# Two graph attention layers, then a mixture of feed-forward experts

A Trainium2 kernel in raw Bass, and a series of changes to it. Each change is traced through the code, then its result is given.

Edges are processed in batches of eight steps, ten batches to an iteration. SP loads place rows, GpSimd gathers node rows into a ring, ScalarE exponentiates scores, VectorE builds one-hots, scores and weighted rows, and TensorE multiplies one-hots with rows into PSUM, whose results VectorE adds to per-node sums. In the second layer the queues of SP, ScalarE, VectorE and TensorE interleave these edge steps with the stages of a feed-forward mixture that works on groups of four node tiles and a last single tile, at positions fixed by `step_of`. Each engine runs its own instruction stream, and semaphores such as `s_oht`, `s_admp`, `s_wt`, `s_add`, `s_log` and `s_bop` order the engines against each other. A wait in one queue therefore holds every later edge step and stage of that queue.

## The inputs

The reference program's inputs, by name, type and shape:

~~~text
x: float32 [6250, 256]
src: int32 [106250]
dst: int32 [106250]
L0_gnn_W1: float32 [256, 256]
L0_gnn_a_src1: float32 [4, 64]
L0_gnn_a_dst1: float32 [4, 64]
L0_gnn_b1: float32 [256]
L0_gnn_W2: float32 [256, 256]
L0_gnn_a_src2: float32 [1, 256]
L0_gnn_a_dst2: float32 [1, 256]
L0_gnn_b2: float32 [256]
L0_ffn_Wr: float32 [256, 8]
L0_ffn_br: float32 [8]
L0_ffn_W1: float32 [8, 256, 256]
L0_ffn_b1: float32 [8, 256]
L0_ffn_g1: float32 [8, 256]
L0_ffn_be1: float32 [8, 256]
L0_ffn_m1: float32 [8, 256]
L0_ffn_v1: float32 [8, 256]
L0_ffn_W2: float32 [8, 256, 256]
L0_ffn_b2: float32 [8, 256]
L0_ffn_g2: float32 [8, 256]
L0_ffn_be2: float32 [8, 256]
L0_ffn_m2: float32 [8, 256]
L0_ffn_v2: float32 [8, 256]
L0_ffn_Wo: float32 [8, 256, 256]
L0_ffn_bo: float32 [8, 256]
~~~

## The kernel

This version passes the check below. Parts that the changes do not touch are left out, as marked.

~~~python
from contextlib import ExitStack
import numpy as np
import concourse.bass as bass
from concourse import mybir
F32 = mybir.dt.float32
F32R = mybir.dt.float32r
BF16 = mybir.dt.bfloat16
I32 = mybir.dt.int32
ALU = mybir.AluOpType
ACT = mybir.ActivationFunctionType
AX = mybir.AxisListType
P = 128
LN_EPS = 1e-5
BN_EPS = 1e-3
SLOPE = 0.2
BATCH = 8
UNIT = 4
BODY = 80
RING = 40
RING2 = 20
PARTS = 3
GT = 4
SUM_TILES = 16
def build_program(nc, x, src, dst, gnn, ffn, out):
    N, F = x.shape
    E = src.shape[0]
    NT = -(-N // P)
    LAST = N - (NT - 1) * P
    ET = -(-E // P)
    EG = -(-ET // P)
    STEPS = -(-(ET + NT - 1) // BODY) * BODY
    ITERS = STEPS // BODY
    NB = BODY // BATCH
    RB = RING // BATCH
    KC = F // P
    HEADS = [gnn[0]["a_src"].shape[0], gnn[1]["a_src"].shape[0]]
    HMAX = max(HEADS)
    ROW = F + 2 * HMAX
    X = ffn["Wr"].shape[1]
    TB = 7
    assert NT % TB == 0 and N == (NT - 1) * P + LAST and KC == 2
    SC = STEPS // 2
    SG = -(-STEPS // P)
    rows_dram = [nc.dram_tensor(f"node_rows_{l}", [NT * P, F + 2 * H], F32, kind="Internal").ap()
                 for l, H in enumerate(HEADS)]
    place_dram = nc.dram_tensor("edge_places", [STEPS, P], BF16, kind="Internal").ap()
    with ExitStack() as whole:
        def sb(name, shape, dt=F32):
            return whole.enter_context(nc.sbuf_tensor(name, shape, dt))
        ps = whole.enter_context(nc.psum_tensor("ps", [P, 8, 512], F32))
# ... lines 51 to 62 left out
        with ExitStack() as first:
            acc = first.enter_context(nc.sbuf_tensor("acc", [P, NT, ROW], F32))
            w_aug = first.enter_context(nc.sbuf_tensor("w_aug", [P, 2, KC, F + 2 * HMAX], F32))
# ... lines 66 to 70 left out
def prepare(nc, g):
    P_, E, ET, EG, STEPS, SC, SG, NT, F, KC, HMAX, HEADS = (
# ... lines 73 to 75 left out
    TABLE = 2 * STEPS // BATCH
# ... lines 77 to 80 left out
    with ExitStack() as ctx:
        def sb(name, shape, dt=F32):
            return ctx.enter_context(nc.sbuf_tensor(name, shape, dt))
        def sem(name):
            return ctx.enter_context(nc.semaphore(name))
# ... lines 86 to 171 left out
            def then(ins):
                done[0] += 1
                ins.then_inc(s_v, 1)
                dve.wait_ge(s_v, done[0])
# ... lines 176 to 271 left out
def transform(nc, g, layer):
    N, F, NT, LAST, KC, ROW, TB, HMAX = (g[k] for k in ("N", "F", "NT", "LAST", "KC", "ROW", "TB", "HMAX"))
    H = g["HEADS"][layer]
    C = F // H
    ps, ident, acc, bias_rows, w_aug, scores = (g[k] for k in ("ps", "ident", "acc", "bias_rows", "w_aug", "scores"))
    x, rows_dram = g["x"], g["rows_dram"][layer]
    with ExitStack() as ctx:
        def sb(name, shape, dt=F32):
            return ctx.enter_context(nc.sbuf_tensor(f"{name}{layer}", shape, dt))
        def sem(name):
            return ctx.enter_context(nc.semaphore(f"{name}{layer}"))
# ... lines 283 to 310 left out
        R = NT // TB
        tail_rows = LAST
        @block.sync
        def _(sp):
            if layer == 0:
                def load(i, last=False):
                    for j in range(TB):
                        sp.wait_ge(s_xn, i * TB + j + 1)
                        if last and j == TB - 1:
                            sp.dma_start(inp[0:tail_rows, j, :], x[(NT - 1) * P:N, :]).then_inc(s_in[j], 16)
                        else:
                            sp.dma_start(inp[:, j, :], x[bass.ds((i * TB + j) * P, P), :]).then_inc(s_in[j], 16)
                with sp.Fori(0, R - 1) as i:
                    load(i)
                load(R - 1, last=True)
        @block.gpsimd
        def _(pool):
            def store(i):
                pool.wait_ge(s_row, (i + 1) * TB)
                pool.wait_ge(s_sco, (i + 1) * TB)
                nc.gpsimd.tensor_copy(acc[:, bass.ds(i * TB, TB), F + H:F + 2 * H],
                                      scores[:, bass.ds(i * TB, TB), 0:H]).then_inc(s_asco, 1)
                pool.wait_ge(s_asco, i + 1)
                pool.dma_start(rows_dram.rearrange("(n p) c -> p n c", p=P)[:, bass.ds(i * TB, TB), :],
                               acc[:, bass.ds(i * TB, TB), 0:F + 2 * H]).then_inc(s_store, 16)
# ... lines 336 to 366 left out
            def tile_products(i, j):
                n = i * TB + j
                dve.wait_ge(s_tr, n + 1)
                nc.vector.tensor_copy(xT[:, j % 2, :, :],
                                      ps[:, j % 2, 0:KC * P].rearrange("p (k q) -> p k q", k=KC)).then_inc(s_xT, 1)
                dve.wait_ge(s_mm, n + 1)
                nc.vector.tensor_copy(scores[:, bass.ds(n, 1), 0:2 * H],
                                      ps[:, 4 + j % 2, 0:2 * H].unsqueeze(1)).then_inc(s_sco, 1)
# ... lines 375 to 424 left out
            def transposes(i, j):
                pe.wait_ge(s_xn, TB + i * TB + j + 1)
                for k in range(KC):
                    mm = nc.tensor.transpose(ps[:, j % 2, k * P:(k + 1) * P], xn[:, j, k * P:(k + 1) * P], ident[:, :])
                mm.then_inc(s_tr, 1)
            def product(i, j):
                pe.wait_ge(s_xT, i * TB + j + 1)
                for k in range(KC):
                    nc.tensor.matmul(ps[:, 2 + j % 2, 0:F], xT[:, j % 2, k, :],
                                     w_aug[:, layer, k, 0:F], start=k == 0, stop=k == KC - 1)
                for k in range(KC):
                    mm = nc.tensor.matmul(ps[:, 4 + j % 2, 0:2 * H], xT[:, j % 2, k, :],
                                          w_aug[:, layer, k, F:F + 2 * H], start=k == 0, stop=k == KC - 1)
                mm.then_inc(s_mm, 1)
# ... lines 439 to 444 left out
def guards(nc, g, layer, sb, sem):
    NT, HMAX = g["NT"], g["HMAX"]
    H = g["HEADS"][layer]
    M = 2 * H
# ... lines 449 to 460 left out
    def on_gpsimd(pool):
        pool.wait_ge(s_top_p, 1)
        nc.gpsimd.partition_all_reduce(top[:, :], top_p[:, :], P, bass.bass_isa.ReduceOp.max).then_inc(s_top, 1)
    def on_scalar(act):
        act.wait_ge(s_self, 1)
        nc.scalar.activation(self_w[:, :, :], self_e[:, :, :], ACT.Exp).then_inc(s_selfw, 1)
    def on_vector(dve):
        done = [0]
        def then(ins):
            done[0] += 1
            ins.then_inc(s_c, 1)
            dve.wait_ge(s_c, done[0])
# ... lines 473 to 493 left out
def edge_parts(nc, g, layer, sb, sem, table, s_table, sums, ring_slots, node_of):
    F, NT, ITERS = g["F"], g["NT"], g["ITERS"]
    H = g["HEADS"][layer]
    W = F + H
    ROW = F + 2 * H
    M = 2 * H
    NB = BODY // BATCH
    RU = ring_slots // UNIT
    NU = BODY // UNIT
    BU = BATCH // UNIT
    GROUP = BODY // 2
    GB = GROUP // BATCH
# ... lines 506 to 510 left out
    LASTB = ITERS * NB - 1
# ... lines 512 to 529 left out
    s_admp = sem("adm_product_ready")
    s_adm = sem("adm_summed")
    s_e = sem("score_chain")
    s_scores = sem("scores_ready")
    s_w = sem("weights_ready")
    s_oh = sem("onehot_ready")
    s_wt = sem("weighted")
    s_prod = sem("products_ready")
    s_add = sem("sums_added")
    s_rows_free = sem("place_rows_free")
    s_zero = sem("zeros_set")
    def slots_of(unit):
        return ring[:, unit % RU * UNIT:(unit % RU + 1) * UNIT, :]
    class Parts:
        sums_added = s_add
        @staticmethod
        def sync_batch(sp, i, jb):
            b = i * NB + jb
            sp.wait_ge(s_rows_free, b + 1)
            sp.sem_inc(s_sp_turn, 1)
            rows = g["place_dram"][bass.ds(b * BATCH, BATCH), :].rearrange("s p -> (s p)")
            sp.dma_start(onehot_t[:, jb % 2, :], rows.partition_broadcast(P)).then_inc(s_prow[jb % 2], 16)
# ... lines 552 to 566 left out
        def scalar_start(act):
            nc.scalar.activation(idx[:, 0, :], edge_src[:, 0:GROUP], ACT.Copy).then_inc(s_idx, 1)
        @staticmethod
        def scalar_batch(act, i, jb):
            nj = (jb + 1) % NB
            b1 = i * NB + jb + 1
            if H == 1:
                nc.scalar.activation(place_now[:, nj % 2, :], edge_place[:, bass.ds(b1 * BATCH, BATCH)], ACT.Copy)
            act.wait_ge(s_scores, b1 + 1)
            nc.scalar.activation(weight[:, nj % 2, :, :], e_less[:, nj % 2, :, :], ACT.Exp).then_inc(s_w, 1)
        @staticmethod
        def scalar_index(act, i, jb, last):
            if jb % GB == 0 and not (last and jb + GB == NB):
                half = jb // GB + 1
                group = i * (NB // GB) + half
                act.wait_ge(s_prod, (group - 1) * (GROUP // UNIT) + RU)
                nc.scalar.activation(idx[:, half % 2, :], edge_src[:, bass.ds(group * GROUP, GROUP)],
                                     ACT.Copy).then_inc(s_idx, 1)
        @staticmethod
        def scalar_first(act):
            if H == 1:
                nc.scalar.activation(place_now[:, 0, :], edge_place[:, 0:BATCH], ACT.Copy)
            act.wait_ge(s_scores, 1)
            nc.scalar.activation(weight[:, 0, :, :], e_less[:, 0, :, :], ACT.Exp).then_inc(s_w, 1)
        @staticmethod
        def vector_start(dve):
            nc.vector.memset(zero_w[:, :], 0.0).then_inc(s_zero, 1)
            nc.vector.memset(zero_r[:, :], 0.0).then_inc(s_zero, 1)
            dve.sem_inc(s_rows_free, 2)
        @staticmethod
        def scores_of(dve, i, jb, stage):
            b = i * NB + jb
            h = jb % 2
            if stage == "node one-hot":
                dve.wait_ge(s_prow[h], (i * (NB // 2) + jb // 2 + 1) * 16)
                nc.vector.tensor_scalar(onehot_t[:, h, :], onehot_t[:, h, :], g["part_iota"][:, 0:1], None,
                                        ALU.is_equal).then_inc(s_oht, 1)
            if stage == "sum":
                dve.wait_ge(s_admp, b + 1)
                dve.sem_inc(s_rows_free, 1)
                nc.vector.tensor_reduce(
                    adm[:, h, :, :],
                    ps[:, 4, 0:BATCH * M * PARTS].rearrange("p (s m q) -> p s m q", s=BATCH, q=PARTS),
                    AX.X, ALU.add).then_inc(s_adm, 1)
                dve.wait_ge(s_adm, b + 1)
                for u in range(BU):
                    unit = jb * BU + u
                    dve.wait_ge(s_gath[unit % RU], (i * (NU // RU) + unit // RU + 1) * 16 * UNIT)
                    ins = nc.vector.tensor_tensor(
                        e_sum[:, h, u * UNIT:(u + 1) * UNIT, :], slots_of(unit)[:, :, F + H:F + 2 * H],
                        adm[:, h, u * UNIT:(u + 1) * UNIT, 0:H], ALU.add)
                ins.then_inc(s_e, 1)
            if stage == "leaky":
                dve.wait_ge(s_e, 2 * b + 1)
                nc.vector.scalar_tensor_tensor(e_leaky[:, h, :, :], e_sum[:, h, :, :], SLOPE, e_sum[:, h, :, :],
                                               ALU.mult, ALU.max).then_inc(s_e, 1)
            if stage == "less guard":
                dve.wait_ge(s_e, 2 * b + 2)
                nc.vector.tensor_tensor(e_less[:, h, :, :], e_leaky[:, h, :, :], adm[:, h, :, H:M], ALU.subtract
                                        ).then_inc(s_scores, 1)
        @staticmethod
        def weigh(dve, i, jb, u):
            b = i * NB + jb
            h = jb % 2
            if u == 0:
                if H > 1:
                    places = edge_place[:, bass.ds(b * BATCH, BATCH)]
                    nc.vector.tensor_tensor(onehot[:, h, :, :],
                                            g["lane"][:, :].unsqueeze(1).to_broadcast([P, BATCH, P]),
                                            places.unsqueeze(2).to_broadcast([P, BATCH, P]), ALU.is_equal
                                            ).then_inc(s_oh, 1)
                dve.wait_ge(s_w, b + 1)
            if H == 1:
                for j in range(u * UNIT, (u + 1) * UNIT):
                    ins = nc.vector.tensor_scalar(onehot[:, h, j, :], g["lane"][:, :],
                                                  place_now[:, h, j:j + 1], weight[:, h, j, :],
                                                  ALU.is_equal, ALU.mult)
            else:
                w_rows = slots_of(jb * BU + u)[:, :, 0:W].rearrange("p s (h c) -> p s h c", h=H)
                ins = nc.vector.tensor_tensor(
                    w_rows, w_rows, weight[:, h, u * UNIT:(u + 1) * UNIT, :].unsqueeze(3).to_broadcast(
                        [P, UNIT, H, W // H]), ALU.mult)
            ins.then_inc(s_wt, 1)
        @staticmethod
        def add_batch(dve, i, jb, which, state):
            b = i * NB + jb
            if which == 0:
                _, state["nodes"] = nc.values_load_multi_w_load_instructions(
                    batch_nodes[:, bass.ds(b * 2, 2)], engines=[dve.engine], min_val=0,
                    max_val=sums.shape[1] - 1,
                    skip_runtime_bounds_check_because="prepare() keeps it to the node tiles")
                dve.wait_ge(s_prod, (b + 1) * BU + RU)
            if not (isinstance(i, int) and b == 0 and which == 0):
                dve.wait_ge(s_add, 2 * b + which)
            tile = sums[:, bass.ds(state["nodes"][which], 1), 0:W].rearrange("p a c -> p (a c)")
            nc.vector.tensor_tensor(tile, ps[:, 2 * (jb % 2) + which, 0:W], tile, ALU.add).then_inc(s_add, 1)
        @staticmethod
        def vector_first(dve):
            for stage in ("node one-hot", "sum", "leaky", "less guard"):
                Parts.scores_of(dve, 0, 0, stage)
            for u in range(BU):
                Parts.weigh(dve, 0, 0, u)
            Parts.scores_of(dve, 0, 1, "node one-hot")
        @staticmethod
        def vector_piece(dve, i, j, last, state):
            jb, piece = j // BATCH, j % BATCH
            if piece in (2, 3) and not (isinstance(i, int) and i == 0 and jb == 0):
                Parts.add_batch(dve, i if jb else i - 1, (jb - 1) % NB, piece - 2, state)
            i1, jb1 = i + (jb + 1) // NB, (jb + 1) % NB
            if not (last and jb == NB - 1):
                if piece == 0:
                    Parts.scores_of(dve, i1, jb1, "sum")
                if piece == 1:
                    Parts.scores_of(dve, i1, jb1, "leaky")
                    Parts.scores_of(dve, i1, jb1, "less guard")
                if piece in (3, 5):
                    Parts.weigh(dve, i1, jb1, piece // 4)
            if piece == 6 and not (last and jb >= NB - 2):
                Parts.scores_of(dve, i + (jb + 2) // NB, (jb + 2) % NB, "node one-hot")
        @staticmethod
        def vector_last(dve, state):
            for which in (0, 1):
                Parts.add_batch(dve, ITERS - 1, NB - 1, which, state)
        @staticmethod
        def tensor_start(pe):
            pe.sem_inc(s_prod, RU)
            pe.wait_ge(s_table, 1)
            pe.wait_ge(s_zero, 2)
        @staticmethod
        def node_products(pe, i, jb):
            b = i * NB + jb
            _, nodes = nc.values_load_multi_w_load_instructions(
                step_node[0:1, bass.ds(b * BATCH, BATCH)], engines=[pe.engine], min_val=0, max_val=NT - 1,
                skip_runtime_bounds_check_because="prepare() keeps it to the node tiles")
            pe.wait_ge(s_oht, b + 1)
            if not isinstance(i, int) or b >= 1:
                pe.wait_ge(s_adm, b)
            for j in range(BATCH):
                mm = nc.tensor.matmul(ps[:, 4, j * M * PARTS:(j + 1) * M * PARTS],
                                      onehot_t[:, jb % 2, j * P:(j + 1) * P],
                                      table[:, bass.ds(nodes[j], 1), 0:M * PARTS].rearrange("p a c -> p (a c)"),
                                      start=True, stop=True)
            mm.then_inc(s_admp, 1)
        @staticmethod
        def tensor_step(pe, i, j, last, state):
            jb, q = j // BATCH, j % BATCH
            b = i * NB + jb
            first_bank = 2 * (jb % 2)
            if q == 0:
                _, state["banks"] = nc.values_load_multi_w_load_instructions(
                    step_bank[0:1, bass.ds(b * BATCH, BATCH)], engines=[pe.engine], min_val=0, max_val=1,
                    skip_runtime_bounds_check_because="a comparison's outcome")
                if not isinstance(i, int) or b >= 2:
                    pe.wait_ge(s_add, 2 * b - 2)
                nc.tensor.matmul(ps[:, first_bank + 1, 0:W], zero_w[:, :], zero_r[:, 0:W], start=True, stop=False,
                                 skip_group_check=True)
                if H > 1:
                    pe.wait_ge(s_oh, b + 1)
                pe.wait_ge(s_wt, (b + 1) * BU)
            bank = ps[:, first_bank, 0:W] if q == 0 else \
                ps[:, bass.ds(state["banks"][q] + first_bank, 1), 0:W].rearrange("p a c -> p (a c)")
            mm = nc.tensor.matmul(bank, onehot[:, jb % 2, q, :], ring[:, (jb * BATCH + q) % ring_slots, 0:W],
                                  start=q == 0, stop=q == BATCH - 1, skip_group_check=True)
            if q % UNIT == UNIT - 1:
                mm.then_inc(s_prod, 1)
            if q == BATCH - 1 and not (last and jb >= NB - 2):
                Parts.node_products(pe, i + (jb + 2) // NB, (jb + 2) % NB)
    return Parts
def first_edges(nc, g):
    F, NT, ITERS, HEADS = g["F"], g["NT"], g["ITERS"], g["HEADS"]
    H = HEADS[0]
    W = F + H
    acc = g["acc"]
    NB = BODY // BATCH
    with ExitStack() as ctx:
        def sb(name, shape, dt=F32):
            return ctx.enter_context(nc.sbuf_tensor(f"{name}0", shape, dt))
        def sem(name):
            return ctx.enter_context(nc.semaphore(f"{name}0"))
# ... lines 746 to 749 left out
        def loop(eng, body):
            body(0, False)
            with eng.Fori(1, ITERS - 1) as i:
                body(i, False)
            body(ITERS - 1, True)
        @block.sync
        def _(sp):
            def body(i, last):
                for jb in range(NB):
                    parts.sync_batch(sp, i, jb)
            loop(sp, body)
        @block.gpsimd
        def _(pool):
            guard_pool(pool)
            def body(i, last):
                for jb in range(NB):
                    parts.gpsimd_batch(pool, i, jb)
            loop(pool, body)
        @block.scalar
        def _(act):
            parts.scalar_start(act)
            guard_act(act)
            parts.scalar_first(act)
            def body(i, last):
                for jb in range(NB):
                    if not (last and jb == NB - 1):
                        parts.scalar_batch(act, i, jb)
                    parts.scalar_index(act, i, jb, last)
            loop(act, body)
        @block.vector
        def _(dve):
            state = {}
            guard_dve(dve)
            parts.vector_start(dve)
# ... lines 784 to 788 left out
            def body(i, last):
                for j in range(BODY):
                    parts.vector_piece(dve, i, j, last, state)
            loop(dve, body)
            parts.vector_last(dve, state)
        @block.tensor
        def _(pe):
            state = {}
            parts.tensor_start(pe)
            parts.node_products(pe, 0, 0)
            parts.node_products(pe, 0, 1)
            def body(i, last):
                for j in range(BODY):
                    parts.tensor_step(pe, i, j, last, state)
            loop(pe, body)
def edges_and_mixture(nc, g):
    N, F, NT, LAST, KC, X, ITERS = (g[k] for k in ("N", "F", "NT", "LAST", "KC", "X", "ITERS"))
    ps, ident, bias_rows = g["ps"], g["ident"], g["bias_rows"]
    ffn, x, out = g["ffn"], g["x"], g["out"]
    rows_dram = g["rows_dram"][1]
    W = F + 1
    NB = BODY // BATCH
    TOK = GT * P
    GROUPS = (NT - 1) // GT
    assert NT - 1 == GROUPS * GT and GROUPS + 1 >= ITERS
    PRE_STEPS = (0, 4, 7, 10, 13, 16, 19, 22, 24)
    PRE = len(PRE_STEPS) - 1
    with ExitStack() as ctx:
        def sb(name, shape, dt=F32):
            return ctx.enter_context(nc.sbuf_tensor(f"m_{name}", shape, dt))
        def sem(name):
            return ctx.enter_context(nc.semaphore(f"m_{name}"))
        w_hi = sb("w_hi", [P, 3, X, KC, F], F32R)
        w_lo = sb("w_lo", [P, 3, X, KC, F], F32R)
        h_hi = sb("h_hi", [P, 2, KC, TOK], F32R)
        h_lo = sb("h_lo", [P, 2, KC, TOK], F32R)
# ... lines 825 to 848 left out
        def xr_half(half, tiles):
            return xr[:, bass.ds(half, 1), 0:tiles, :].rearrange("p a n f -> p (a n) f")
        assert TOK == KC * F
        table, self_w, s_table, guard_pool, guard_act, guard_dve = guards(nc, g, 1, sb, sem)
# ... lines 853 to 871 left out
        CH = 2 * KC * X
        NSM = 2 * 5 * KC * X + 3 + KC - 1
        NW = 3 * X
        def products_of(tiles):
            yield "hidden", 0, 0, 0, 7
            yield "hidden", 0, 0, 1, 5
            for e in range(X):
                yield "hidden", 1, e, 0, 5
                yield "hidden", 1, e, 1, 6
                if e + 1 < X:
                    yield "hidden", 0, e + 1, 0, 7
                    yield "hidden", 0, e + 1, 1, 5
                yield "output", 2, e, 0, 6
                if tiles > 2:
                    yield "output", 2, e, 1, 7
        slots = list(products_of(GT))
        SLOTS = len(slots)
        hidden = [(m, e, c) for kind, m, e, c, _ in slots if kind == "hidden"]
        rank = {k: n for n, k in enumerate(hidden)}
        def step_of(k):
            if k < 0:
                return PRE_STEPS[k + PRE]
            return PRE_STEPS[-1] + (BODY - PRE_STEPS[-1]) * k // SLOTS
        def outputs_before(grp, tiles, e, c):
            return grp * 2 * X + e * (2 if tiles > 2 else 1) + c
        def slots_of_group(tiles):
            return len(list(products_of(tiles)))
        def schedule(eng, edge, ffn_part):
            def iteration(i, edges, group, tiles, last=False):
                for k in range(-PRE, SLOTS if tiles != 1 else slots_of_group(1)):
                    ffn_part(i, group, tiles, k)
                    if edges:
                        for j in range(step_of(k), step_of(k + 1)):
                            edge(i, j, last)
# ... lines 906 to 913 left out
        def _(sp):
# ... lines 915 to 927 left out
            def edge(i, j, last):
                jb = j // BATCH + 2
                if j % BATCH == 0 and not (last and jb >= NB):
                    parts.sync_batch(sp, i + jb // NB, jb % NB)
            def load_group(grp, tiles):
                if tiles == 1:
                    sp.dma_start(xr[0:LAST, GROUPS % 2, 0, :], x[(NT - 1) * P:N, :]).then_inc(s_x, 16)
                    sp.dma_start(own[:, 0:1, :], rows_dram[(NT - 1) * P:NT * P, :].rearrange(
                        "(n p) c -> p n c", p=P)).then_inc(s_own, 16)
                else:
                    sp.dma_start(xr_half(grp % 2, GT), x[bass.ds(grp * TOK, TOK), :].rearrange(
                        "(n p) f -> p n f", p=P)).then_inc(s_x, 16)
                    sp.dma_start(own[:, :, :], rows_dram[bass.ds(grp * TOK, TOK), :].rearrange(
                        "(n p) c -> p n c", p=P)).then_inc(s_own, 16)
# ... lines 942 to 944 left out
            def part(i, grp, tiles, k):
                if grp is None:
                    if k >= 0:
                        n = k // 2
                        if k % 2 or n >= NW:
                            return
                        if n >= 2:
                            sp.wait_ge(s_wlo, n - 1)
                        sp.dma_start(w_raw[:, n % 2, :].rearrange("p (k n) -> p k n", n=F),
                                     ffn[("W1", "W2", "Wo")[n // X]][n % X].rearrange("(k p) n -> p k n", p=P)
                                     ).then_inc(s_raw[n % 2], 16)
                    return
                if k == -PRE:
                    pass
                half = grp % 2
                if k == 4:
                    nxt = grp + 1
                    if tiles == GT:
# ... lines 963 to 965 left out
                        sp.sem_inc(s_sp_turn, 1)
                        load_group(nxt, GT if not isinstance(nxt, int) or nxt < GROUPS else 1)
                if k == slots_of_group(tiles) - 1:
                    sp.wait_ge(s_ya, 1 + grp * GT * X + tiles * X)
                    sp.sem_inc(s_sp_turn, 1)
                    if tiles == 1:
                        sp.dma_start(out[(NT - 1) * P:N, :], xr[0:LAST, GROUPS % 2, 0, :]).then_inc(s_out, 16)
                    else:
                        sp.dma_start(out[bass.ds(grp * TOK, TOK), :].rearrange("(n p) f -> p n f", p=P),
                                     xr_half(half, GT)).then_inc(s_out, 16)
# ... lines 976 to 978 left out
        def _(pool):
            guard_pool(pool)
            def body(i):
                for jb in range(NB):
                    parts.gpsimd_batch(pool, i, jb)
            with pool.Fori(0, ITERS) as i:
                body(i)
        @block.scalar
        def _(act):
# ... lines 988 to 993 left out
            def edge(i, j, last):
                jb, q = j // BATCH, j % BATCH
                if q == 1 and not (last and jb == NB - 1):
                    parts.scalar_batch(act, i, jb)
                if q == 7:
                    parts.scalar_index(act, i, jb, last)
            def part(i, grp, tiles, k):
                if grp is None:
                    if k >= 0:
                        n = k // 2
                        if k % 2 or n >= NW:
                            return
                        act.wait_ge(s_raw[n % 2], 16 * (n // 2 + 1))
                        nc.scalar.activation(w_hi[:, n // X, n % X, :, :].rearrange("p k n -> p (k n)"),
                                             w_raw[:, n % 2, :], ACT.Copy).then_inc(s_whi, 1)
                    return
                T = tiles * P
                if k == -PRE + 2:
                    act.wait_ge(s_st, grp + 1)
                    nc.scalar.activation(rstd[:, 0:tiles, :], mv[:, 0:tiles, 1:2], ACT.Sqrt, bias=eps[:, 0:1]
                                         ).then_inc(s_sq, 1)
                if k == -PRE + 1:
                    act.wait_ge(s_own_free, grp + 1)
                    if tiles == GT:
                        nc.scalar.activation(sums[:, bass.ds((grp % (SUM_TILES // GT)) * GT, GT), :],
                                             eps[:, 2:3].unsqueeze(1).to_broadcast([P, GT, W]), ACT.Copy
                                             ).then_inc(s_zer, 1)
                if k == -PRE + 3:
                    for c in range(KC):
                        act.wait_ge(s_tr, grp * KC + c + 1)
                        nc.scalar.activation(h_f[:, c, 0:T], ps[:, 5 + c, 0:T], ACT.Copy).then_inc(s_xf, 1)
                        nc.scalar.activation(x_hi[:, c, 0:T], ps[:, 5 + c, 0:T], ACT.Copy).then_inc(s_xhi, 1)
                if k == -PRE + 4:
                    act.wait_ge(s_lm, grp + 1)
                    nc.scalar.activation(prob[:, 0:tiles, :], logit[:, 0:tiles, :], ACT.Exp).then_inc(s_ex, 1)
                if k >= 0:
                    kind, m, e, c, bank = list(products_of(tiles))[k]
                    if kind == "output":
                        return
                    r = rank[(m, e, c)]
                    if r < 2:
                        act.wait_ge(s_log, grp + 1)
                        act.wait_ge(s_xlo, grp * KC + KC)
                    else:
                        act.wait_ge(s_hlo, grp * CH + r - 1)
                    act.wait_ge(s_h, grp * CH + r + 1)
# ... lines 1040 to 1047 left out
        def _(dve):
            done = [0]
            state = {}
            def then(ins):
                done[0] += 1
                ins.then_inc(s_bnc, 1)
                dve.wait_ge(s_bnc, done[0])
# ... lines 1055 to 1070 left out
            def edge(i, j, last):
                parts.vector_piece(dve, i, j, last, state)
                if last and j == BODY - 1:
                    parts.vector_last(dve, state)
            def part(i, grp, tiles, k):
                if grp is None:
                    if k >= 0:
                        n = k // 2
                        if k % 2 or n >= NW:
                            return
                        dve.wait_ge(s_whi, n + 1)
                        nc.vector.tensor_tensor(w_lo[:, n // X, n % X, :, :].rearrange("p k n -> p (k n)"),
                                                w_raw[:, n % 2, :],
                                                w_hi[:, n // X, n % X, :, :].rearrange("p k n -> p (k n)").bitcast(F32),
                                                ALU.subtract).then_inc(s_wlo, 1)
                    return
                T = tiles * P
                half = grp % 2
                mine = xr_half(half, tiles)
                def my_tile(q):
                    return xr[:, bass.ds(half, 1), q, :].rearrange("p a f -> p (a f)")
                if k == -PRE:
                    dve.wait_ge(s_x, 16 * grp + 16)
                    dve.wait_ge(s_own, 16 * grp + 16)
# ... lines 1095 to 1097 left out
                    nc.vector.tensor_tensor(mine, mine, bias_rows[:, 1, :].unsqueeze(1).to_broadcast([P, tiles, F]),
                                            ALU.add).then_inc(s_c, 1)
                if k == -PRE + 1:
                    if isinstance(grp, int) and grp >= ITERS - 1:
                        dve.wait_ge(parts.sums_added, 2 * NB * ITERS)
                    else:
                        dve.wait_ge(parts.sums_added, 2 * NB * (grp + 1))
                    dve.wait_ge(s_c, grp * 6 + 1)
# ... lines 1106 to 1124 left out
                    ins.then_inc(s_st, 1)
                if k == -PRE + 2:
                    if tiles == GT:
                        dve.wait_ge(s_zer, grp + 1)
                    dve.wait_ge(s_sq, grp + 1)
                    nc.vector.reciprocal(rstd[:, 0:tiles, :], rstd[:, 0:tiles, :]).then_inc(s_c, 1)
                    dve.wait_ge(s_c, grp * 6 + 6)
                    for q in range(tiles):
                        nc.vector.tensor_scalar(xn[:, q, 0:F], my_tile(q), mv[:, q, 0:1], rstd[:, q, :],
                                                ALU.subtract, ALU.mult).then_inc(s_xn, 1)
                if k == -PRE + 3:
                    for c in range(KC):
                        dve.wait_ge(s_xhi, grp * KC + c + 1)
                        nc.vector.tensor_tensor(x_lo[:, c, 0:T], h_f[:, c, 0:T], x_hi[:, c, 0:T].bitcast(F32),
                                                ALU.subtract).then_inc(s_xlo, 1)
                if k == -PRE + 4:
                    dve.wait_ge(s_log, grp + 1)
                    nc.vector.tensor_tensor(logit[:, 0:tiles, :], ps[:, 7, 0:tiles * X].rearrange("p (n e) -> p n e", e=X),
                                            br[:, :].unsqueeze(1).to_broadcast([P, tiles, X]), ALU.add
                                            ).then_inc(s_r, 1)
                    dve.wait_ge(s_r, grp * 4 + 1)
                    nc.vector.tensor_reduce(lmax[:, 0:tiles, :], logit[:, 0:tiles, :], AX.X, ALU.max).then_inc(s_r, 1)
                    dve.wait_ge(s_r, grp * 4 + 2)
                    nc.vector.tensor_tensor(logit[:, 0:tiles, :], logit[:, 0:tiles, :],
                                            lmax[:, 0:tiles, :].to_broadcast([P, tiles, X]), ALU.subtract
                                            ).then_inc(s_lm, 1)
                if k == -PRE + 5:
                    dve.wait_ge(s_ex, grp + 1)
                    nc.vector.tensor_reduce(lsum[:, 0:tiles, :], prob[:, 0:tiles, :], AX.X, ALU.add).then_inc(s_r, 1)
                    dve.wait_ge(s_r, grp * 4 + 3)
                    nc.vector.reciprocal(lsum[:, 0:tiles, :], lsum[:, 0:tiles, :]).then_inc(s_r, 1)
                    dve.wait_ge(s_r, grp * 4 + 4)
                    nc.vector.tensor_tensor(prob[:, 0:tiles, :], prob[:, 0:tiles, :],
                                            lsum[:, 0:tiles, :].to_broadcast([P, tiles, X]), ALU.mult
                                            ).then_inc(s_pr, 1)
                if k == -PRE + 6:
                    dve.wait_ge(s_pt, grp + 1)
                    nc.vector.tensor_copy(probT[:, 0:tiles, :], ps[0:X, 5, 0:T].rearrange("e (n p) -> e n p", p=P)
                                          ).then_inc(s_ptc, 1)
                if k == -PRE + 7:
                    for q in range(tiles):
                        if q % 2 == 0:
                            dve.wait_ge(s_bop, grp * 2 + q // 2 + 1)
                        nc.vector.tensor_tensor(my_tile(q), ps[:, 7 - q // 2, (q % 2) * F:(q % 2 + 1) * F],
                                                my_tile(q), ALU.add).then_inc(s_yin, 1)
                if k >= 0:
                    kind, m, e, c, bank = list(products_of(tiles))[k]
                    if kind == "hidden":
                        r = rank[(m, e, c)]
                        dve.wait_ge(s_hhi, grp * CH + r + 1)
                        nc.vector.tensor_tensor(h_lo[:, m, c, 0:T], h_f[:, r % 2, 0:T],
                                                h_hi[:, m, c, 0:T].bitcast(F32), ALU.subtract).then_inc(s_hlo, 1)
                    else:
                        for q in range(2 * c, min(2 * c + 2, tiles)):
                            n = e * tiles + q
                            if q % 2 == 0:
                                dve.wait_ge(s_y, outputs_before(grp, tiles, e, c) + 1)
                            if e == 0:
                                dve.wait_ge(s_yin, grp * GT + q + 1)
                            else:
                                dve.wait_ge(s_ya, 1 + grp * GT * X + n - tiles + 1)
                            nc.vector.scalar_tensor_tensor(
                                my_tile(q), ps[:, bank, (q % 2) * F:(q % 2 + 1) * F], prob[:, q, e:e + 1],
                                my_tile(q), ALU.mult, ALU.add).then_inc(s_ya, 1)
            schedule(dve, edge, part)
        @block.tensor
        def _(pe):
            state = {}
            parts.tensor_start(pe)
            parts.node_products(pe, 0, 0)
            parts.node_products(pe, 0, 1)
            def edge(i, j, last):
                parts.tensor_step(pe, i, j, last, state)
            def split_product(bank, a_hi, a_lo, b_hi, b_lo):
                pairs = [(a_hi[k], b_hi[k]) for k in range(KC)] + [(a_lo[k], b_hi[k]) for k in range(KC)] + \
                    [(a_hi[k], b_lo[k]) for k in range(KC)]
                for n, (a, b) in enumerate(pairs):
                    mm = nc.tensor.matmul(bank, a, b, start=n == 0, stop=n == len(pairs) - 1)
                return mm
            def part(i, grp, tiles, k):
                if grp is None:
                    return
                T = tiles * P
                if k == -PRE + 3:
                    pe.wait_ge(s_ya, 1 + grp * GT * X)
                    pe.wait_ge(s_wlo, NW)
                    pe.wait_ge(s_xn, grp * GT + tiles)
                    for c in range(KC):
# ... lines 1213 to 1215 left out
                        mm.then_inc(s_tr, 1)
                if k == -PRE + 4:
                    pe.wait_ge(s_xf, grp * KC + KC)
                    for q in range(tiles):
                        for c in range(KC):
                            mm = nc.tensor.matmul(ps[:, 7, q * X:(q + 1) * X], h_f[:, c, q * P:(q + 1) * P],
                                                  wr[:, c, :], start=c == 0, stop=c == KC - 1)
                    mm.then_inc(s_log, 1)
                if k == -PRE + 5:
                    pe.wait_ge(s_xhi, grp * KC + KC)
                    pe.wait_ge(s_pr, grp + 1)
                    for q in range(tiles):
                        mm = nc.tensor.transpose(ps[0:X, 5, q * P:(q + 1) * P], prob[:, q, :], ident[:, :])
                    mm.then_inc(s_pt, 1)
                if k == -PRE + 6:
                    pe.wait_ge(s_ptc, grp + 1)
                    for q in range(tiles):
                        mm = nc.tensor.matmul(ps[:, 7 - q // 2, (q % 2) * F:(q % 2 + 1) * F], probT[:, q, :],
                                              bo[:, :], start=True, stop=True)
                        if q % 2 or q == tiles - 1:
                            mm.then_inc(s_bop, 1)
                if k == 0:
                    pe.wait_ge(s_xlo, grp * KC + KC)
                    pe.wait_ge(s_yin, grp * GT + tiles)
                if k < 0:
                    return
                kind, m, e, c, bank = list(products_of(tiles))[k]
                done_before = 1 + grp * GT * X
                if kind == "hidden":
                    if m == 1 and c == 0:
                        pe.wait_ge(s_hlo, grp * CH + rank[(0, e, KC - 1)] + 1)
                    if bank == 6 and e >= 1:
                        pe.wait_ge(s_ya, done_before + (e - 1) * tiles + min(2, tiles))
                    if bank == 7 and e >= 2:
                        pe.wait_ge(s_ya, done_before + (e - 1) * tiles)
                    if m == 0 and c == 1 and e >= 1:
                        pe.wait_ge(s_hhi, grp * CH + rank[(1, e - 1, 0)] + 1)
                    cols = slice(c * P, (c + 1) * P)
                    a_hi = [w_hi[:, m, e, kc, cols] for kc in range(KC)]
                    a_lo = [w_lo[:, m, e, kc, cols] for kc in range(KC)]
                    if m == 0:
                        b_hi, b_lo = [x_hi[:, kc, 0:T] for kc in range(KC)], [x_lo[:, kc, 0:T] for kc in range(KC)]
                    else:
                        b_hi, b_lo = [h_hi[:, 0, kc, 0:T] for kc in range(KC)], [h_lo[:, 0, kc, 0:T] for kc in range(KC)]
                    split_product(ps[:, bank, 0:T], a_hi, a_lo, b_hi, b_lo).then_inc(s_h, 1)
                else:
                    if c == 0:
                        pe.wait_ge(s_hlo, grp * CH + rank[(1, e, KC - 1)] + 1)
                    elif e + 1 < X:
                        pe.wait_ge(s_hhi, grp * CH + rank[(0, e + 1, 0)] + 1)
                    else:
                        pe.wait_ge(s_ya, done_before + e * tiles)
                    for q in range(2 * c, min(2 * c + 2, tiles)):
# ... lines 1269 to 1276 left out
_GNN = ("W", "a_src", "a_dst", "b")
_FFN = ("Wr", "br", "W1", "b1", "g1", "be1", "m1", "v1", "W2", "b2", "g2", "be2", "m2", "v2", "Wo", "bo")
_INS = ["x", "src", "dst"] + [f"L0_gnn_{n}{l}" for l in (1, 2) for n in _GNN] + [f"L0_ffn_{n}" for n in _FFN]
def kernel(**inputs):
# ... lines 1281 to 1286 left out
    for name in _INS:
        a = _np.ascontiguousarray(inputs[name])
        arrays[f"in_{name}_dram"] = a
        aps[name] = nc.dram_tensor(f"in_{name}_dram", a.shape, _mybir.dt.from_np(a.dtype), kind="ExternalInput").ap()
    shape = arrays["in_x_dram"].shape
    out = nc.dram_tensor("out_0_dram", shape, _mybir.dt.float32, kind="ExternalOutput").ap()
# ... lines 1293 to 1295 left out
    r = _run(nc, [arrays], core_ids=[0])
    return r.results[0]["out_0_dram"]
~~~

## The check

Each version is built for the chip and then run in the instruction-level simulator with its race detector on. The run must end, and the outputs must be finite and agree with the reference within bounds. A version can fail by a data race (a PSUM bank conflict among them), a semaphore race, a deadlock, NaN or inf, wrong values, a read of memory that it has not written, or a refusal by the build. The simulator fills memory that was never written with NaN and refuses most reads of bytes that still belong to an earlier tile.

## Change 1, to the kernel above

~~~diff
--- before.py
+++ after.py
@@ -681,7 +681,7 @@
                     Parts.scores_of(dve, i1, jb1, "less guard")
                 if piece in (3, 5):
                     Parts.weigh(dve, i1, jb1, piece // 4)
-            if piece == 6 and not (last and jb >= NB - 2):
+            if piece == 4 and not (last and jb >= NB - 2):
                 Parts.scores_of(dve, i + (jb + 2) // NB, (jb + 2) % NB, "node one-hot")
         @staticmethod
         def vector_last(dve, state):
~~~

The change moves the vector engine's "node one-hot" stage for the batch two ahead from piece 6 to piece 4 of `vector_piece`, ahead of the second `weigh` call. Two things are to be checked: whether the `s_prow` wait can be met without any vector work queued behind it, and whether the half of `onehot_t` it rewrites is no longer being read by an earlier `node_products`.

At piece 4 of batch b the stage for batch b + 2 waits on `s_prow[h]`, raised by the load in `sync_batch`. For that batch the load waits until `s_rows_free` is b + 3. `vector_start` supplies 2 and each "sum" supplies 1, so the sums of batches 0 to b are needed. The sum of b is issued at piece 0 of batch b - 1, or in `vector_first` for b = 0. In the mixture SP issues that load at the first step of batch b, and its `s_wlo` and `s_ya` waits ahead of it count vector parts of the same or earlier stages. The second `weigh`, now behind the stage, is not needed.

NB = 10 is even, so batch b + 2 shares its half with batch b. The readers are the eight matmuls of `node_products` for b, and the last carries `mm.then_inc(s_admp, 1)`. The Trainium skill's TensorE page says matmuls complete in program order. "sum" waits for that count before raising `s_rows_free`, the load waits for `s_rows_free`, and the in-place compare waits for the load. Both writes follow the reads.

Verdict: it passes the check.

Result: the version passed the check.

## Change 2, to the kernel above

~~~diff
--- before.py
+++ after.py
@@ -811,8 +811,8 @@
     TOK = GT * P
     GROUPS = (NT - 1) // GT
     assert NT - 1 == GROUPS * GT and GROUPS + 1 >= ITERS
-    PRE_STEPS = (0, 4, 7, 10, 13, 16, 19, 22, 24)
-    PRE = len(PRE_STEPS) - 1
+    PRE_STEPS = 24
+    PRE = 6
     with ExitStack() as ctx:
         def sb(name, shape, dt=F32):
             return ctx.enter_context(nc.sbuf_tensor(f"m_{name}", shape, dt))
@@ -890,8 +890,8 @@
         rank = {k: n for n, k in enumerate(hidden)}
         def step_of(k):
             if k < 0:
-                return PRE_STEPS[k + PRE]
-            return PRE_STEPS[-1] + (BODY - PRE_STEPS[-1]) * k // SLOTS
+                return PRE_STEPS * (k + PRE) // PRE
+            return PRE_STEPS + (BODY - PRE_STEPS) * k // SLOTS
         def outputs_before(grp, tiles, e, c):
             return grp * 2 * X + e * (2 if tiles > 2 else 1) + c
         def slots_of_group(tiles):
@@ -1137,7 +1137,6 @@
                         dve.wait_ge(s_xhi, grp * KC + c + 1)
                         nc.vector.tensor_tensor(x_lo[:, c, 0:T], h_f[:, c, 0:T], x_hi[:, c, 0:T].bitcast(F32),
                                                 ALU.subtract).then_inc(s_xlo, 1)
-                if k == -PRE + 4:
                     dve.wait_ge(s_log, grp + 1)
                     nc.vector.tensor_tensor(logit[:, 0:tiles, :], ps[:, 7, 0:tiles * X].rearrange("p (n e) -> p n e", e=X),
                                             br[:, :].unsqueeze(1).to_broadcast([P, tiles, X]), ALU.add
@@ -1148,7 +1147,7 @@
                     nc.vector.tensor_tensor(logit[:, 0:tiles, :], logit[:, 0:tiles, :],
                                             lmax[:, 0:tiles, :].to_broadcast([P, tiles, X]), ALU.subtract
                                             ).then_inc(s_lm, 1)
-                if k == -PRE + 5:
+                if k == -PRE + 4:
                     dve.wait_ge(s_ex, grp + 1)
                     nc.vector.tensor_reduce(lsum[:, 0:tiles, :], prob[:, 0:tiles, :], AX.X, ALU.add).then_inc(s_r, 1)
                     dve.wait_ge(s_r, grp * 4 + 3)
@@ -1157,11 +1156,10 @@
                     nc.vector.tensor_tensor(prob[:, 0:tiles, :], prob[:, 0:tiles, :],
                                             lsum[:, 0:tiles, :].to_broadcast([P, tiles, X]), ALU.mult
                                             ).then_inc(s_pr, 1)
-                if k == -PRE + 6:
+                if k == -PRE + 5:
                     dve.wait_ge(s_pt, grp + 1)
                     nc.vector.tensor_copy(probT[:, 0:tiles, :], ps[0:X, 5, 0:T].rearrange("e (n p) -> e n p", p=P)
                                           ).then_inc(s_ptc, 1)
-                if k == -PRE + 7:
                     for q in range(tiles):
                         if q % 2 == 0:
                             dve.wait_ge(s_bop, grp * 2 + q // 2 + 1)
@@ -1227,14 +1225,13 @@
                     for q in range(tiles):
                         mm = nc.tensor.transpose(ps[0:X, 5, q * P:(q + 1) * P], prob[:, q, :], ident[:, :])
                     mm.then_inc(s_pt, 1)
-                if k == -PRE + 6:
+                if k == 0:
                     pe.wait_ge(s_ptc, grp + 1)
                     for q in range(tiles):
                         mm = nc.tensor.matmul(ps[:, 7 - q // 2, (q % 2) * F:(q % 2 + 1) * F], probT[:, q, :],
                                               bo[:, :], start=True, stop=True)
                         if q % 2 or q == tiles - 1:
                             mm.then_inc(s_bop, 1)
-                if k == 0:
                     pe.wait_ge(s_xlo, grp * KC + KC)
                     pe.wait_ge(s_yin, grp * GT + tiles)
                 if k < 0:
~~~

The change replaces eight uneven preliminary stages with six equal ones, merging vector stages and moving the tensor engine's `bo` products to `k == 0`. Two things are to be checked: whether the tensor engine reaches its `s_log` increment without vector edge steps queued behind the vector's wait at `-PRE + 3`, and whether it reaches `s_bop` at `k == 0` without those behind the wait at `-PRE + 5`.

Before zero, `step_of(k)` is now 4 · (k + 6), so stage `-PRE + 3` stands before step 12 and `-PRE + 4` before step 16. The vector waits `dve.wait_ge(s_log, grp + 1)` at the former, with steps 0 to 11 done. The tensor engine raises `s_log` at the latter, after its steps 12 to 15. Step 15 (jb = 1, q = 7) calls `node_products` for batch 10i + 3, which waits for `s_oht` at 10i + 4.

The vector has made two one-hots in `vector_first` and one at piece 6 of each of 10i + 1 batches, 10i + 3 in all. The next belongs to step 14, behind its `s_log` wait. The vector waits for `s_log`, `s_log` waits for tensor step 15, and step 15 waits for vector step 14: the circle is closed.

`s_bop` holds a second fault. The vector waits for it before step 20, and the tensor engine raises it after step 23, whose `node_products` needs the one-hot of step 22. Step 12 comes earlier, so the `s_log` circle stops the queues first.

Verdict: it deadlocks.

Result: the version deadlocked.

~~~text
DeadlockException: Deadlock detected!
simulate(): machine quiescent with 7 timeline(s) still parked — deadlock:
  Core 0: DVE waits for PE, PE waits for DVE.
  The program has branches, so an instruction said to be still to come may never run.
  Core 0: DVE is stuck at I-11664 (TensorTensor, kernel.py:1141): m_logits_ready (Sem241) is 0 and must be >= 1. PE I-15775 (Matmult, kernel.py:1219) would add 1, but comes 25 instructions after I-15706, where PE is stuck; 4 more instructions would add to it.
  Core 0: PE is stuck at I-15706 (EventSemaphore, just before kernel.py:705): m_onehot_t_ready (Sem206) is 13 and must be >= 14. DVE I-11577 (TensorScalarPtr, kernel.py:602) adds 1 on each pass of its loop, and DVE is stuck in that loop at I-11664; 17 more instructions would add to it.
[cut]
~~~

## Change 3, to the kernel above

~~~diff
--- before.py
+++ after.py
@@ -670,8 +670,8 @@
         @staticmethod
         def vector_piece(dve, i, j, last, state):
             jb, piece = j // BATCH, j % BATCH
-            if piece in (2, 3) and not (isinstance(i, int) and i == 0 and jb == 0):
-                Parts.add_batch(dve, i if jb else i - 1, (jb - 1) % NB, piece - 2, state)
+            if piece in (2, 4) and not (isinstance(i, int) and i == 0 and jb == 0):
+                Parts.add_batch(dve, i if jb else i - 1, (jb - 1) % NB, piece // 2 - 1, state)
             i1, jb1 = i + (jb + 1) // NB, (jb + 1) % NB
             if not (last and jb == NB - 1):
                 if piece == 0:
@@ -811,8 +811,8 @@
     TOK = GT * P
     GROUPS = (NT - 1) // GT
     assert NT - 1 == GROUPS * GT and GROUPS + 1 >= ITERS
-    PRE_STEPS = (0, 4, 7, 10, 13, 16, 19, 22, 24)
-    PRE = len(PRE_STEPS) - 1
+    PRE_STEPS = 24
+    PRE = 6
     with ExitStack() as ctx:
         def sb(name, shape, dt=F32):
             return ctx.enter_context(nc.sbuf_tensor(f"m_{name}", shape, dt))
@@ -890,8 +890,8 @@
         rank = {k: n for n, k in enumerate(hidden)}
         def step_of(k):
             if k < 0:
-                return PRE_STEPS[k + PRE]
-            return PRE_STEPS[-1] + (BODY - PRE_STEPS[-1]) * k // SLOTS
+                return PRE_STEPS * (k + PRE) // PRE
+            return PRE_STEPS + (BODY - PRE_STEPS) * k // SLOTS
         def outputs_before(grp, tiles, e, c):
             return grp * 2 * X + e * (2 if tiles > 2 else 1) + c
         def slots_of_group(tiles):
@@ -1137,7 +1137,6 @@
                         dve.wait_ge(s_xhi, grp * KC + c + 1)
                         nc.vector.tensor_tensor(x_lo[:, c, 0:T], h_f[:, c, 0:T], x_hi[:, c, 0:T].bitcast(F32),
                                                 ALU.subtract).then_inc(s_xlo, 1)
-                if k == -PRE + 4:
                     dve.wait_ge(s_log, grp + 1)
                     nc.vector.tensor_tensor(logit[:, 0:tiles, :], ps[:, 7, 0:tiles * X].rearrange("p (n e) -> p n e", e=X),
                                             br[:, :].unsqueeze(1).to_broadcast([P, tiles, X]), ALU.add
@@ -1148,7 +1147,7 @@
                     nc.vector.tensor_tensor(logit[:, 0:tiles, :], logit[:, 0:tiles, :],
                                             lmax[:, 0:tiles, :].to_broadcast([P, tiles, X]), ALU.subtract
                                             ).then_inc(s_lm, 1)
-                if k == -PRE + 5:
+                if k == -PRE + 4:
                     dve.wait_ge(s_ex, grp + 1)
                     nc.vector.tensor_reduce(lsum[:, 0:tiles, :], prob[:, 0:tiles, :], AX.X, ALU.add).then_inc(s_r, 1)
                     dve.wait_ge(s_r, grp * 4 + 3)
@@ -1157,11 +1156,10 @@
                     nc.vector.tensor_tensor(prob[:, 0:tiles, :], prob[:, 0:tiles, :],
                                             lsum[:, 0:tiles, :].to_broadcast([P, tiles, X]), ALU.mult
                                             ).then_inc(s_pr, 1)
-                if k == -PRE + 6:
+                if k == -PRE + 5:
                     dve.wait_ge(s_pt, grp + 1)
                     nc.vector.tensor_copy(probT[:, 0:tiles, :], ps[0:X, 5, 0:T].rearrange("e (n p) -> e n p", p=P)
                                           ).then_inc(s_ptc, 1)
-                if k == -PRE + 7:
                     for q in range(tiles):
                         if q % 2 == 0:
                             dve.wait_ge(s_bop, grp * 2 + q // 2 + 1)
@@ -1227,14 +1225,13 @@
                     for q in range(tiles):
                         mm = nc.tensor.transpose(ps[0:X, 5, q * P:(q + 1) * P], prob[:, q, :], ident[:, :])
                     mm.then_inc(s_pt, 1)
-                if k == -PRE + 6:
+                if k == 0:
                     pe.wait_ge(s_ptc, grp + 1)
                     for q in range(tiles):
                         mm = nc.tensor.matmul(ps[:, 7 - q // 2, (q % 2) * F:(q % 2 + 1) * F], probT[:, q, :],
                                               bo[:, :], start=True, stop=True)
                         if q % 2 or q == tiles - 1:
                             mm.then_inc(s_bop, 1)
-                if k == 0:
                     pe.wait_ge(s_xlo, grp * KC + KC)
                     pe.wait_ge(s_yin, grp * GT + tiles)
                 if k < 0:
~~~

The change moves the second `add_batch` from piece 3 to piece 4, and regroups the preliminary stages into six equal ones with the `bo` products at `k == 0`. Two things are to be checked: whether every addition counted by the `parts.sums_added` wait precedes that wait in the vector queue, and whether the tensor engine reaches `s_log` and `s_bop` without vector steps queued behind their waits.

Stage `-PRE + 1` now has `step_of` 24 · 1 // 6 = 4, so the vector issues it after steps 0 to 3 and ahead of step 4. There it waits on `parts.sums_added` for `2 * NB * (grp + 1)`, which is both additions of all ten batches in iterations 0 to grp. Weights are split in a pass with `grp is None`, whose 3X loads at every second slot fill the 6X slots of one iteration, so group 0 meets edge iteration 1, and group grp meets iteration grp + 1. The last batch of iteration grp is added there, at jb = 0 with `i - 1`: first at step 2, second now at piece 4, step 4.

By the wait the count is 20 · grp + 18 + 1, one short of 20 · (grp + 1). Only `add_batch` raises `s_add`, and the missing increment is the vector's own, queued behind the wait. The vector waits for itself.

The other place is faulty too: `s_log` is awaited before step 12 but raised after tensor step 15, which needs vector step 14; `s_bop` is awaited before step 20 but raised after step 23, which needs step 22. Both lie behind step 4.

Verdict: it deadlocks.

Result: the version deadlocked.

~~~text
DeadlockException: Deadlock detected!
simulate(): machine quiescent with 5 timeline(s) still parked — deadlock:
  Core 0: DVE waits for an instruction of its own.
  The program has branches, so an instruction said to be still to come may never run.
  Core 0: DVE is stuck at I-21448 (FusedRegOps, just before kernel.py:1106): m_sums_added (Sem215) is 19 and must be >= 20. DVE I-11482 (TensorTensor, kernel.py:662) adds 1 on each pass of its loop, and DVE is stuck in that loop at I-21448; 41 more instructions would add to it.
  Core 0: ACT is stuck at I-21405 (FusedRegOps, just before kernel.py:1018): m_own_rows_used (Sem230) is 0 and must be >= 1. DVE I-11502 (TensorTensor, kernel.py:1106) would add 1, but comes 2 instructions after I-21448, where DVE is stuck; 4 more instructions would add to it.
[cut]
~~~

## Change 4, on top of change 1

~~~diff
--- before.py
+++ after.py
@@ -1192,7 +1192,6 @@
             state = {}
             parts.tensor_start(pe)
             parts.node_products(pe, 0, 0)
-            parts.node_products(pe, 0, 1)
             def edge(i, j, last):
                 parts.tensor_step(pe, i, j, last, state)
             def split_product(bank, a_hi, a_lo, b_hi, b_lo):
@@ -1227,14 +1226,13 @@
                     for q in range(tiles):
                         mm = nc.tensor.transpose(ps[0:X, 5, q * P:(q + 1) * P], prob[:, q, :], ident[:, :])
                     mm.then_inc(s_pt, 1)
-                if k == -PRE + 6:
+                if k == 0:
                     pe.wait_ge(s_ptc, grp + 1)
                     for q in range(tiles):
                         mm = nc.tensor.matmul(ps[:, 7 - q // 2, (q % 2) * F:(q % 2 + 1) * F], probT[:, q, :],
                                               bo[:, :], start=True, stop=True)
                         if q % 2 or q == tiles - 1:
                             mm.then_inc(s_bop, 1)
-                if k == 0:
                     pe.wait_ge(s_xlo, grp * KC + KC)
                     pe.wait_ge(s_yin, grp * GT + tiles)
                 if k < 0:
~~~

The change drops the initial `node_products(pe, 0, 1)` call in `edges_and_mixture` and moves the tensor engine's `bo` products from `-PRE + 6` to `k == 0`. Two things are to be checked: whether the vector's `s_bop` waits can be met without vector edge steps queued behind them, and whether every batch's `s_admp` count is still reached before `scores_of` and later `node_products` depend on it.

`PRE_STEPS` puts stage `-PRE + 7` before step 22 and `k == 0` before step 24, so the tensor engine runs steps 22 and 23 before `mm.then_inc(s_bop, 1)`. Step 23 calls `node_products` for jb = 4. That needs the one-hot from piece 4 of jb = 2, step 20, and the sum of jb = 3 from step 16. The vector has passed both when it waits, so this place holds.

`tensor_step` calls `node_products` only for two batches ahead, so batches 0 and 1 depend on the calls before the loop. In the mixture only `parts.node_products(pe, 0, 0)` remains, and `s_admp` reaches 1. At step 0 the vector's "sum" for batch 1 waits for 2. The tensor engine finishes batch 0's products and at step 7 calls `node_products` for batch 2, which waits for `s_oht` at 3. `vector_first` made only two one-hots; the third is at piece 4 of batch 0, behind the blocked step 0. Vector waits for the second `s_admp`, tensor engine for the third `s_oht`: neither can move.

Verdict: it deadlocks.

Result: the version deadlocked.

~~~text
DeadlockException: Deadlock detected!
simulate(): machine quiescent with 17 timeline(s) still parked — deadlock:
  core 0 I-10922: parked on SemWait { wait: SyncWait { sync_type: semaphore, id: 207, ant_name: Some("m_adm_product_ready"), wait_mode: sem_ge_imm, wait_value: Some(2), wait_reg: None }, receive_overhead_ns: 11 }
  core 0 I-13879: parked on SemWait { wait: SyncWait { sync_type: semaphore, id: 206, ant_name: Some("m_onehot_t_ready"), wait_mode: sem_ge_imm, wait_value: Some(3), wait_reg: None }, receive_overhead_ns: 12 }
  core 0 I-9139: parked on SemWait { wait: SyncWait { sync_type: semaphore, id: 216, ant_name: Some("m_place_rows_free"), wait_mode: sem_ge_imm, wait_value: Some(4), wait_reg: None }, receive_overhead_ns: 0 }
[cut]
~~~

## Change 5, to the kernel above

~~~diff
--- before.py
+++ after.py
@@ -1157,7 +1157,7 @@
                     nc.vector.tensor_tensor(prob[:, 0:tiles, :], prob[:, 0:tiles, :],
                                             lsum[:, 0:tiles, :].to_broadcast([P, tiles, X]), ALU.mult
                                             ).then_inc(s_pr, 1)
-                if k == -PRE + 6:
+                if k == -PRE + 5:
                     dve.wait_ge(s_pt, grp + 1)
                     nc.vector.tensor_copy(probT[:, 0:tiles, :], ps[0:X, 5, 0:T].rearrange("e (n p) -> e n p", p=P)
                                           ).then_inc(s_ptc, 1)
~~~

The change moves the vector engine's copy of the transposed probabilities into `probT` from stage `-PRE + 6` to stage `-PRE + 5`, after the normalisation of `prob`. Two things are to be checked: whether the tensor engine reaches its `s_pt` increment without vector work queued behind the moved wait, and whether the previous group's `bo` products have finished reading `probT` when the copy overwrites it.

Stage `-PRE + 5` stands before step 16 on both engines. The vector's part raises `s_pr` with the normalisation and then waits for `s_pt`. The tensor engine's part of the same stage waits for `s_xhi` and `s_pr`, transposes `prob` and raises `s_pt`. Ahead of it lie tensor steps 0 to 15. The last calls `node_products` for jb = 3, which needs the one-hot of vector step 14 and the sum of jb = 2 from step 8. Its waits at earlier stages, `s_ya`, `s_wlo`, `s_xn` and `s_xf`, rest on vector and scalar parts of earlier stages, groups or passes. Nothing behind the moved wait is needed.

`probT` is read by the `bo` products at `-PRE + 6`, and with four tiles q = 1 and q = 3 raise `s_bop`, two per group. In the previous group's `-PRE + 7` the vector waited for `grp * 2 + q // 2 + 1` at q = 2, which covers the product of q = 3. The Trainium skill's TensorE page says matmuls complete in program order, so all four had read `probT`. That wait precedes this copy in the vector's queue, and `s_ptc` still orders the copy before this group's products.

Verdict: it passes the check.

Result: the version passed the check.
